# A change to a kernel

A Trainium2 kernel in Tile for eight cores. Each change is traced through the code before it is run; then its result is given, and at the end why.

## The inputs

From the reference program:

~~~python
kernel_name = 'mk_hybrid_d1_jaxref_r8_e53c9d'
~~~

The reference program's inputs, by name, type and shape, before any split over the cores:

~~~text
L0_attn_a_x: bfloat16 [32, 256, 128]
L0_attn_a_W_qkva: bfloat16 [384, 128]
L0_attn_a_gamma: bfloat16 [128]
L0_attn_b_wq: bfloat16 [128, 128]
L0_attn_b_wk: bfloat16 [128, 128]
L0_attn_b_wv: bfloat16 [128, 128]
L0_attn_b_wo: bfloat16 [128, 128]
L0_ffn_norm_weight: bfloat16 [128]
L0_ffn_gate_w: bfloat16 [8, 128]
L0_ffn_w1: bfloat16 [8, 256, 128]
L0_ffn_b1: bfloat16 [8, 256]
L0_ffn_w2: bfloat16 [8, 128, 256]
L0_ffn_b2: bfloat16 [8, 128]
~~~

## The kernel

This version passes the check below.

~~~python
import numpy as np
from concourse import mybir
import concourse.bass as bass
from concourse.masks import make_identity
F32 = mybir.dt.float32
BF16 = mybir.dt.bfloat16
OP = mybir.AluOpType
AF = mybir.ActivationFunctionType
AX = mybir.AxisListType
P = 128
NB = 4
NE = 8
L = P - 1
ISSUE = {"sem": 0.17}
BONUS = {"p": 140, ("a0", 0): 150, ("f0", 0): 120, ("a0", 2): 90, ("b0", 0): 80, ("b0", 1): 75, ("f0", 2): 70,
         ("b0", 2): 60, ("b0", 3): 55, ("f1", 0): 40, ("f1", 2): 30, ("f1", 3): 20, "g": 200}
def _split(side):
    res, grp = [], None
    for tok in side.replace("(", " ( ").replace(")", " ) ").split():
        if tok == "(":
            grp = []
        elif tok == ")":
            res.append(grp)
            grp = None
        elif grp is not None:
            grp.append(tok)
        else:
            res.append(tok)
    return res
def _rearrange(arr, pattern, **sizes):
    left, right = (_split(x) for x in pattern.split("->"))
    dims = dict(sizes)
    names, shape = [], []
    for ax, n in zip(left, arr.shape):
        grp = ax if isinstance(ax, list) else [ax]
        known = 1
        for g in grp:
            if g in dims:
                known *= dims[g]
        for g in grp:
            if g not in dims:
                dims[g] = n // known
        names += grp
        shape += [dims[g] for g in grp]
    arr = arr.reshape(shape)
    flat = [g for ax in right for g in (ax if isinstance(ax, list) else [ax])]
    arr = arr.transpose([names.index(g) for g in flat])
    out = []
    for ax in right:
        n = 1
        for g in (ax if isinstance(ax, list) else [ax]):
            n *= dims[g]
        out.append(n)
    return arr.reshape(out)
class View:
    def __init__(self, tile, chain, ids):
        self.tile, self.chain, self.ids = tile, chain, ids
    def __getitem__(self, idx):
        return View(self.tile, self.chain + [("get", (idx,), {})], self.ids[idx])
    def rearrange(self, pattern, **sizes):
        return View(self.tile, self.chain + [("rearrange", (pattern,), sizes)], _rearrange(self.ids, pattern, **sizes))
    def broadcast_to(self, shape):
        return View(self.tile, self.chain + [("broadcast_to", (shape,), {})], np.broadcast_to(self.ids, shape))
    def unsqueeze(self, axis):
        return View(self.tile, self.chain + [("unsqueeze", (axis,), {})], np.expand_dims(self.ids, axis))
    def real(self):
        cur = self.tile.get()
        for how, args, kw in self.chain:
            cur = cur[args[0]] if how == "get" else getattr(cur, how)(*args, **kw)
        return cur
    def cols(self):
        return int(np.prod(self.ids.shape[1:]))
class Lazy:
    queues, group = {}, ""
    def __init__(self, pool, shape, dtype, key=None, nbufs=1, ready=0.0, **kw):
        self.pool, self.shape, self.dtype, self.key, self.bufs, self.kw = pool, shape, dtype, key, nbufs, kw
        self.tile, self.todo, self.slot, self.free_at = None, 0, key is None, 0.0
        if key is not None:
            self.queue = Lazy.queues.setdefault((key, Lazy.group if key[1] == "mm" else Lazy.group[0]), [])
            self.queue.append(self)
        n = int(np.prod(shape[1:]))
        self.ids = np.broadcast_to(np.arange(n).reshape([1] + list(shape[1:])), shape)
        self.writer = [None] * n
        self.readers = [[] for _ in range(n)]
        self.ready = ready
        self.last_pe = None
    def get(self):
        if self.tile is None:
            self.tile = self.pool.tile(self.shape, self.dtype, **self.kw)
        return self.tile
    def __getitem__(self, idx):
        return View(self, [("get", (idx,), {})], self.ids[idx])
class LazyPool:
    def __init__(self, pool, bufs, psum=False):
        self.pool, self.bufs, self.psum = pool, bufs, psum
    def tile(self, shape, dtype, tag=None, bufs=None, name=None, ready=0.0):
        kw = {"name": name}
        if tag is not None:
            kw["tag"] = tag
            if bufs is not None:
                kw["bufs"] = bufs
        t = Lazy(self.pool, shape, dtype, key=None if tag is None else (id(self.pool), tag),
                 nbufs=bufs or self.bufs, ready=ready, **kw)
        t.psum = self.psum
        return t
class Op:
    __slots__ = ("eng", "emit", "cost", "lat", "preds", "succs", "tiles", "prio", "end", "left", "table", "num", "bonus")
class Plan:
    bonus = 0
    def __init__(self):
        self.ops = []
    def add(self, eng, emit, cost, lat, reads, writes, table=None):
        op = Op()
        op.eng, op.emit, op.cost, op.lat, op.table = eng, emit, cost, lat, table
        op.bonus = Plan.bonus
        op.preds, op.succs, op.tiles, op.end, op.num = set(), [], [], None, len(self.ops)
        seen = set()
        for views, wr in ((reads, False), (writes, True)):
            for v in views:
                t = v.tile
                if id(t) not in seen:
                    seen.add(id(t))
                    op.tiles.append(t)
                    t.todo += 1
                for i in np.unique(v.ids[0]):
                    if t.writer[i] is not None:
                        op.preds.add(t.writer[i])
                    if wr:
                        op.preds.update(t.readers[i])
        for views, wr in ((reads, False), (writes, True)):
            for v in views:
                t = v.tile
                for i in np.unique(v.ids[0]):
                    if wr:
                        t.writer[i] = op
                        t.readers[i] = []
                    else:
                        t.readers[i].append(op)
        if eng == "PE":
            t = writes[0].tile
            if t.last_pe is not None:
                op.preds.add(t.last_pe)
            if t.last_pe is None or t.kw["name"] != "ot":
                t.last_pe = op
        op.preds.discard(op)
        for p in op.preds:
            p.succs.append(op)
        self.ops.append(op)
        return op
    def run(self):
        for op in reversed(self.ops):
            op.prio = op.cost + op.lat + max((s.prio for s in op.succs), default=0.0)
        for op in self.ops:
            op.prio += op.bonus
        live, freed = {}, {}
        eng_free, table = {}, [None]
        ready = [o for o in self.ops if not o.preds]
        for o in self.ops:
            o.left = len(o.preds)
        n = 0
        def start(o):
            t = eng_free.get(o.eng, 0.0)
            for p in o.preds:
                same = p.eng == o.eng
                t = max(t, p.end + (0.0 if same and o.eng == "PE" else 0.1 if same else p.lat))
            need = {}
            for tile in o.tiles:
                t = max(t, tile.ready)
                if not tile.slot:
                    if tile.queue[0] is not tile:
                        return None
                    need.setdefault(tile.key, []).append(tile)
            for key, tiles in need.items():
                spare = tiles[0].bufs - live.get(key, 0)
                fr = freed.get(key, [])
                short = len(tiles) - spare
                if short > 0:
                    return None
                used_fresh = tiles[0].bufs - live.get(key, 0) - len(fr)
                for i in range(max(0, len(tiles) - used_fresh)):
                    t = max(t, sorted(fr)[i] + 0.1)
            return t
        while ready:
            cand = []
            for o in ready:
                t = start(o)
                if t is not None:
                    cand.append((t, o))
            assert cand, "no buffer slots left"
            t0 = min(c[0] for c in cand)
            near = [c for c in cand if c[0] <= t0 + 0.02]
            t, o = max(near, key=lambda c: (c[1].prio, -c[1].num))
            for t2, o2 in cand:
                if o2.eng == o.eng and o2.prio > o.prio and t2 < t + min(0.6 * o.cost, 0.4):
                    t, o = t2, o2
            cost = o.cost
            if o.table is not None and o.table != table[0]:
                cost += 1.28
                table[0] = o.table
            o.end = t + cost
            eng_free[o.eng] = o.end
            for tile in o.tiles:
                if not tile.slot:
                    tile.slot = True
                    tile.queue.pop(0)
                    live[tile.key] = live.get(tile.key, 0) + 1
                    fr = freed.get(tile.key, [])
                    if live[tile.key] + len(fr) > tile.bufs:
                        fr.remove(min(fr))
                tile.todo -= 1
                tile.free_at = max(tile.free_at, o.end)
                if tile.todo == 0 and tile.key is not None:
                    live[tile.key] -= 1
                    freed.setdefault(tile.key, []).append(tile.free_at)
            o.emit()
            n += 1
            ready.remove(o)
            for s in o.succs:
                s.left -= 1
                if s.left == 0:
                    ready.append(s)
        assert n == len(self.ops)
        print('PLAN', max(o.end for o in self.ops), {e: round(sum(o.cost for o in self.ops if o.eng == e), 1) for e in ('PE', 'ACT', 'DVE', 'POOL')})
def _cost(eng, method, out, ins_, kw):
    n = out.cols()
    ptrs = sum(1 for k in ("scalar1", "scalar2", "scalar", "bias", "scale") if isinstance(kw.get(k), View))
    if eng == "PE":
        cols = max([n] + [0]) if method == "matmul" else out.ids.shape[-1]
        return max(0.025, cols * 0.513e-3)
    wide = max([n] + [v.cols() for v in ins_ if v.tile.key is not None or True])
    if eng == "ACT":
        return 0.112 + wide * 0.715e-3 + 0.093 * ptrs
    psum = out.tile.psum or any(v.tile.psum for v in ins_)
    b16 = out.tile.dtype == BF16 and all(v.tile.dtype == BF16 for v in ins_)
    if eng == "DVE":
        if method == "tensor_tensor_scan":
            return 0.05 + n * 2.08e-3
        if method == "reciprocal":
            return 0.067 + n * 8.3e-3
        if method in ("bn_stats",):
            return 0.202
        rate = 1.04e-3
        if not psum:
            if method == "tensor_tensor":
                rate = 0.52e-3 if b16 else 1.04e-3
            elif method in ("tensor_scalar", "tensor_copy", "tensor_scalar_min", "tensor_scalar_add") and not ptrs:
                rate = 0.26e-3 if b16 else 0.52e-3
        return 0.067 + wide * rate + 0.06 * ptrs
    if kw.get("op") == OP.pow:
        return 0.3 + 0.17 * n
    if method == "tensor_tensor":
        return 0.08 + n * 2.0e-3
    if method == "tensor_scalar":
        return 0.1 + n * (2.5e-3 if ptrs else 3.2e-3)
    return 0.07 + n * 1.3e-3
class Eng:
    def __init__(self, plan, name, eng):
        self.plan, self.name, self.eng = plan, name, eng
    def __getattr__(self, method):
        def call(*args, **kw):
            views = [v for v in [*args, *kw.values()] if isinstance(v, View)]
            out = kw.get("out", args[0] if args else None)
            ins_ = [v for v in views if v is not out]
            def emit():
                return getattr(self.eng, method)(*[a.real() if isinstance(a, View) else a for a in args],
                                                 **{k: v.real() if isinstance(v, View) else v for k, v in kw.items()})
            table = {AF.Exp: "exp", AF.Gelu: "gelu"}.get(kw.get("func")) if self.name == "ACT" else None
            return self.plan.add(self.name, emit, _cost(self.name, method, out, ins_, kw), ISSUE["sem"], ins_, [out], table)
        return call
class Queue:
    def __init__(self, plan, name, eng):
        self.plan, self.name, self.eng = plan, name, eng
    def dma_start(self, out, in_):
        reads = [in_] if isinstance(in_, View) else []
        writes = [out] if isinstance(out, View) else []
        def emit():
            self.eng.dma_start(out=out.real() if writes else out, in_=in_.real() if reads else in_)
        self.plan.add(self.name, emit, 0.56, 1.9, reads, writes)
def input_shard_spec():
    return {"L0_attn_a_x": (("core_a", "core_b", "hbm"), None, None)}
def kernel(tc, ins, outs):
    nc = tc.nc
    out = outs[0]
    x_d = ins["L0_attn_a_x"]
    plan = Plan()
    V, S, G, PE = (Eng(plan, n, e) for n, e in (("DVE", nc.vector), ("ACT", nc.scalar), ("POOL", nc.gpsimd), ("PE", nc.tensor)))
    SP = Queue(plan, "SP", nc.sync)
    from contextlib import ExitStack
    with ExitStack() as es:
        const = LazyPool(es.enter_context(tc.sbuf_pool(name="const", bufs=1)), 1, False)
        work = LazyPool(es.enter_context(tc.sbuf_pool(name="work", bufs=1)), 1, False)
        hpool = LazyPool(es.enter_context(tc.sbuf_pool(name="hpool", bufs=6)), 6, False)
        ps = LazyPool(es.enter_context(tc.psum_pool(name="ps", bufs=4)), 4, True)
        psh = LazyPool(es.enter_context(tc.psum_pool(name="psh", bufs=2)), 2, True)
        psa = LazyPool(es.enter_context(tc.psum_pool(name="psa", bufs=2)), 2, True)
        x_tok = const.tile([P, NB, 2, P], BF16, name="x_tok", ready=2.6)
        xf = x_d[:, :, :].rearrange("b (p c) d -> p b (c d)", c=2)
        nc.sync.dma_start(out=x_tok[:, 0:2].rearrange("p b c d -> p b (c d)").real(), in_=xf[:, 0:2])
        wqkva = const.tile([P, 3, P], BF16, name="wqkva", ready=3.4)
        nc.scalar.dma_start(out=wqkva[:].real(), in_=ins["L0_attn_a_W_qkva"].ap().rearrange("(k p) d -> p k d", p=P))
        gam = const.tile([1, P], BF16, name="gam", ready=3.5)
        nc.sync.dma_start(out=gam[:].real(), in_=ins["L0_attn_a_gamma"].ap().unsqueeze(0))
        nc.sync.dma_start(out=x_tok[:, 2:4].rearrange("p b c d -> p b (c d)").real(), in_=xf[:, 2:4])
        nwb = const.tile([P, P], BF16, name="nwb", ready=3.8)
        nc.scalar.dma_start(out=nwb[:].real(), in_=ins["L0_ffn_norm_weight"].ap().unsqueeze(0).broadcast_to([P, P]))
        w1 = const.tile([P, NE, 2, P], BF16, name="w1", ready=6.0)
        w1v = ins["L0_ffn_w1"].ap().rearrange("e (p k) d -> p e (k d)", k=2)
        for g in range(2):
            nc.scalar.dma_start(out=w1[:, 4 * g:4 * g + 4].rearrange("p e k d -> p e (k d)").real(), in_=w1v[:, 4 * g:4 * g + 4])
        gate = const.tile([NE, P], BF16, name="gate", ready=5.5)
        nc.sync.dma_start(out=gate[:].real(), in_=ins["L0_ffn_gate_w"][:, :])
        b1 = const.tile([NE, 2 * P], BF16, name="b1", ready=6.0)
        nc.sync.dma_start(out=b1[:].real(), in_=ins["L0_ffn_b1"][:, :])
        w2 = const.tile([P, NE, 2 * P], BF16, name="w2", ready=8.0)
        nc.sync.dma_start(out=w2[:].real(), in_=ins["L0_ffn_w2"].ap().rearrange("e p f -> p e f"))
        b2 = const.tile([NE, P], BF16, name="b2", ready=6.5)
        nc.scalar.dma_start(out=b2[:].real(), in_=ins["L0_ffn_b2"][:, :])
        wb = const.tile([P, 3, P], BF16, name="wb", ready=8.5)
        for i, k in enumerate(("wq", "wk", "wv")):
            nc.sync.dma_start(out=wb[:, i].real(), in_=ins["L0_attn_b_" + k][:, :])
        wo = const.tile([P, P], BF16, name="wo", ready=8.8)
        nc.sync.dma_start(out=wo[:].real(), in_=ins["L0_attn_b_wo"].ap().rearrange("(h e) d -> e h d", e=8))
        ident = const.tile([P, P], BF16, name="ident")
        ident.ready = 2.0
        make_identity(nc, ident[:].real())
        mhalf = const.tile([P, 4], F32, name="mhalf")
        G.memset(mhalf[:], -0.5)
        triu = const.tile([P, P], BF16, name="triu")
        striu = const.tile([P, P], BF16, name="striu")
        ones = const.tile([P, P], BF16, name="ones")
        xnf = const.tile([P, NB, 2, P], BF16, name="xnf")
        G.memset(xnf[:, :, :, L:P], 1.0)
        gamma = const.tile([P, 1], F32, name="gamma")
        gateT = const.tile([P, 2, NE], BF16, name="gateT")
        waT = const.tile([P, 3, P], BF16, name="waT")
        w1s = const.tile([P, NE, 2, P], BF16, name="w1s")
        w1T = const.tile([P, 16, P], BF16, name="w1T")
        w2T = const.tile([P, 16, P], BF16, name="w2T")
        b2h = const.tile([NE, P], BF16, name="b2h")
        wbp = const.tile([P, 3, 8, 16], BF16, name="wbp")
        wbp_qk = wbp[:, 0:2].rearrange("p k d h -> p (k d h)")
        wbp_v = wbp[:, 2].rearrange("p d h -> p (d h)")
        def prep_a():
            Plan.bonus = BONUS["p"]
            Lazy.group = "p"
            sm_ps = ps.tile([P, 1], BF16, tag="mm", name="sm_ps")
            PE.transpose(sm_ps[:], gam[:], ident[0:1, 0:1])
            V.tensor_copy(out=gamma[:], in_=sm_ps[:])
            wa_ps = psh.tile([P, 3, P], BF16, tag="hp", name="wa_ps")
            for k in range(3):
                PE.transpose(wa_ps[:, k], wqkva[:, k], ident[:])
            V.tensor_scalar(out=waT[:], in0=wa_ps[:], scalar1=gamma[:], scalar2=None, op0=OP.mult)
        def prep_gate():
            Plan.bonus = BONUS["p"]
            Lazy.group = "p"
            gn = const.tile([NE, P], F32, name="gn")
            G.tensor_tensor(out=gn[:], in0=gate[:], in1=nwb[0:NE, :], op=OP.mult)
            gs = const.tile([NE, P], F32, name="gs")
            G.tensor_tensor(out=gs[:], in0=gn[:], in1=gn[:, L:P].broadcast_to([NE, P]), op=OP.subtract)
            hi = const.tile([NE, 2, P], BF16, name="hi")
            G.tensor_copy(out=hi[:, 0], in_=gs[:])
            G.tensor_tensor(out=hi[:, 1], in0=gs[:], in1=hi[:, 0], op=OP.subtract)
            g_ps = ps.tile([P, 2, NE], BF16, tag="mm", name="g_ps")
            for k in range(2):
                PE.transpose(g_ps[:, k], hi[:, k], ident[0:NE, 0:NE])
            V.tensor_copy(out=gateT[:], in_=g_ps[:])
        def prep_w1():
            Plan.bonus = BONUS["p"]
            Lazy.group = "p"
            b_ps = ps.tile([P, 2, NE], BF16, tag="mm", name="b_ps")
            for k in range(2):
                PE.transpose(b_ps[:, k], b1[:, k::2], ident[0:NE, 0:NE])
            for g in range(4):
                es_ = slice(2 * g, 2 * g + 2)
                wn = work.tile([P, 2, 2, P], F32, tag="wn", bufs=2, name="wn")
                G.tensor_tensor(out=wn[:].rearrange("p e k d -> p (e k) d"),
                                in0=w1[:, es_].rearrange("p e k d -> p (e k) d"),
                                in1=nwb[:].unsqueeze(1).broadcast_to([P, 4, P]), op=OP.mult)
                V.tensor_tensor(out=w1s[:, es_].rearrange("p e k d -> p (e k) d"),
                                in0=wn[:].rearrange("p e k d -> p (e k) d"),
                                in1=wn[:, :, :, L:P].rearrange("p e k d -> p (e k) d").broadcast_to([P, 4, P]),
                                op=OP.subtract)
                V.tensor_copy(out=w1s[:, es_, :, L:P].rearrange("p e k d -> p e (k d)"),
                              in_=b_ps[:, :, es_].rearrange("p k e -> p e k"))
                t = psh.tile([P, 4, P], BF16, tag="hp", name="w1p")
                for k in range(4):
                    PE.transpose(t[:, k], w1s[:, 2 * g + k // 2, k % 2], ident[:])
                S.copy(out=w1T[:, g * 4:(g + 1) * 4], in_=t[:])
        def prep_w2():
            Plan.bonus = BONUS["p"]
            Lazy.group = "p"
            for g in range(2):
                t = psh.tile([P, 8, P], BF16, tag="hp", name="w2p")
                for k in range(8):
                    i = g * 8 + k
                    PE.transpose(t[:, k], w2[:, i // 2, i % 2::2], ident[:])
                S.mul(out=w2T[:, g * 8:(g + 1) * 8], in_=t[:], mul=0.5)
            G.tensor_scalar(out=b2h[:], in0=b2[:], scalar1=0.5, scalar2=None, op0=OP.mult)
        def prep_b():
            Plan.bonus = BONUS["p"]
            Lazy.group = "p"
            G.memset(ones[:], 1.0)
            G.affine_select(out=triu[:], in_=ones[:], compare_op=OP.is_ge, fill=0.0, base=0,
                            pattern=[[1, P]], channel_multiplier=-1)
            G.affine_select(out=striu[:], in_=ones[:], compare_op=OP.is_gt, fill=0.0, base=0,
                            pattern=[[1, P]], channel_multiplier=-1)
            G.tensor_copy(out=wbp[:], in_=wb[:].rearrange("p k (h d) -> p k d h", d=8))
        xs = [None] * NB
        def sl2(b):
            return f"{b // 2}"
        def norm(bs, kind):
            n = 2 * len(bs)
            hh = kind + str(bs[0] % 2 if kind == "b" else bs[0])
            st = work.tile([P, 4, 6], F32, tag="st" + hh, name="st")
            mv = work.tile([P, 4, 2], F32, tag="mv" + hh, name="mv")
            src = [xs[b][:, c] if kind != "a" else x_tok[:, b, c] for b in bs for c in range(2)]
            for c in range(n):
                V.bn_stats(out=st[:, c], in_=src[c])
            for c in range(n):
                V.bn_aggr(out=mv[:, c], in_=st[:, c])
            ve = work.tile([P, 4], F32, tag="ve" + hh, name="ve")
            var = mv[:, 0:n, 1]
            if kind == "a":
                V.tensor_scalar(out=ve[:, 0:n], in0=var, scalar1=1e-24 * 1e-5 / P, scalar2=None, op0=OP.max)
            elif kind == "f":
                V.tensor_scalar(out=ve[:, 0:n], in0=var, scalar1=1.0 + 1e-6, scalar2=1e-11, op0=OP.mult, op1=OP.add)
            else:
                V.tensor_scalar(out=ve[:, 0:n], in0=var, scalar1=1e-5, scalar2=None, op0=OP.add)
            rs = work.tile([P, 4], F32, tag="rs" + hh, name="rs")
            rsi = G.tensor_tensor(out=rs[:, 0:n], in0=ve[:, 0:n], in1=mhalf[:, 0:n], op=OP.pow)
            if kind == "f":
                xn = xnf[:, bs[0]:bs[0] + len(bs)].rearrange("p b c d -> p (b c) d")
                w = L
            else:
                xt = work.tile([P, 4, P], BF16, tag="xn" + hh, name="xn")
                xn = xt[:, 0:n]
                w = P
            for c in range(n):
                V.tensor_scalar(out=xn[:, c, 0:w], in0=src[c][:, 0:w], scalar1=mv[:, c, 0:1], scalar2=rs[:, c:c + 1],
                                op0=OP.subtract, op1=OP.mult)
            tp = ps.tile([P, 4, P], BF16, tag="mm", name="tp")
            for c in range(n):
                PE.transpose(tp[:, c], xn[:, c], ident[:])
            xT = work.tile([P, 4 * P], BF16, tag="xT" + hh, name="xT")
            if kind == "a":
                for b in range(len(bs)):
                    S.copy(out=xT[:, b * 256:(b + 1) * 256].rearrange("p (t c) -> p t c", c=2),
                           in_=tp[:, 2 * b:2 * b + 2].rearrange("p c t -> p t c"))
            else:
                E = S.copy if kind == "b" else V.tensor_copy
                E(out=xT[:, 0:n * P], in_=tp[:, 0:n].rearrange("p c t -> p (c t)"))
            if kind != "f":
                return xT
            base = work.tile([P, 4, P], F32, tag="base" + hh, name="base")
            if True:
                vl = work.tile([P, 4], F32, tag="vl" + hh, name="vl")
                G.tensor_scalar(out=vl[:, 0:n], in0=var, scalar1=1e-5, scalar2=None, op0=OP.add)
                rl = work.tile([P, 4], F32, tag="rl" + hh, name="rl")
                G.tensor_tensor(out=rl[:, 0:n], in0=vl[:, 0:n], in1=mhalf[:, 0:n], op=OP.pow)
                mr = work.tile([P, 4], F32, tag="mr" + hh, name="mr")
                G.tensor_tensor(out=mr[:, 0:n], in0=mv[:, 0:n, 0], in1=rl[:, 0:n], op=OP.mult)
                G.tensor_scalar(out=mr[:, 0:n], in0=mr[:, 0:n], scalar1=-1.0, scalar2=None, op0=OP.mult)
                G.tensor_scalar(out=rl[:, 0:n], in0=rl[:, 0:n], scalar1=1.0, scalar2=None, op0=OP.add)
                for c in range(n):
                    G.tensor_scalar(out=base[:, c], in0=src[c], scalar1=rl[:, c:c + 1], scalar2=mr[:, c:c + 1],
                                    op0=OP.mult, op1=OP.add)
            return xT, base
        def stage_a(bs):
            Plan.bonus = BONUS["a" + "0", bs[0]]
            Lazy.group = "a%d" % len(plan.ops)
            nb = len(bs)
            hh = str(bs[0])
            T = nb * 256
            xT = norm(bs, "a")
            if bs[0] == 0:
                prep_a()
                Lazy.group = "a0"
                Plan.bonus = BONUS["a0", 0]
            mm = []
            for k in (2, 1, 0):
                t = ps.tile([P, 512], F32, tag="mm", name=f"a{k}")
                PE.matmul(t[:, 0:T], lhsT=waT[:, k], rhs=xT[:, 0:T], start=True, stop=True)
                mm.append(t)
            a, kv, q = mm
            th = work.tile([P, 512], F32, tag="th" + hh, name="th")
            S.activation(out=th[:, 0:T], in_=a[:, 0:T], func=AF.Tanh, scale=0.5)
            V.tensor_scalar(out=th[:, 0:T], in0=th[:, 0:T], scalar1=0.5, scalar2=0.5, op0=OP.mult, op1=OP.add)
            y = work.tile([P, 512], F32, tag="y" + hh, name="y")
            qy = work.tile([P, 512], BF16, tag="qy" + hh, name="qy")
            qv = qy[:].rearrange("d (b t c) -> d b c t", b=2, c=2)
            r = ps.tile([P, 2, 2, P], F32, tag="mm", name="ra")
            for b in range(nb):
                sl = slice(b * 256, (b + 1) * 256)
                V.tensor_tensor_scan(out=y[:, sl], data0=th[:, sl], data1=kv[:, sl], initial=0.0,
                                     op0=OP.mult, op1=OP.add)
                V.tensor_tensor(out=qy[:, sl], in0=q[:, sl], in1=y[:, sl], op=OP.mult)
                for c in range(2):
                    PE.matmul(r[:, b, c], lhsT=qv[:, b, c], rhs=ident[:], start=True, stop=True)
            x1 = work.tile([P, 2, 2, P], F32, tag="x1" + hh, name="x1")
            V.tensor_tensor(out=x1[:, 0:nb], in0=r[:, 0:nb], in1=x_tok[:, bs[0]:bs[0] + nb], op=OP.add)
            for i, b in enumerate(bs):
                xs[b] = x1[:, i]
        def stage_f(bs, last):
            Plan.bonus = BONUS["f" + str(int(last)), bs[0]]
            Lazy.group = "f%d" % len(plan.ops)
            nb = len(bs)
            n = 2 * nb
            T = n * P
            hh = str(bs[0])
            tT, base = norm(bs, "f")
            lg = ps.tile([P, 4, NE], F32, tag="mm", name="lg")
            for c in range(n):
                for k in range(2):
                    PE.matmul(lg[:, c], lhsT=tT[:, c * P:(c + 1) * P], rhs=gateT[:, k], start=(k == 0), stop=(k == 1))
            g = work.tile([P, 4, NE], F32, tag="g" + hh, name="g")
            V.tensor_copy(out=g[:, 0:n], in_=lg[:, 0:n])
            mx = work.tile([P, 4, NE], F32, tag="mx" + hh, name="mx")
            for c in range(n):
                V.max(out=mx[:, c], in_=g[:, c])
            hm = work.tile([P, 4, 1], F32, tag="hm" + hh, name="hm")
            V.tensor_tensor(out=hm[:, 0:n], in0=mx[:, 0:n, 0:1], in1=mx[:, 0:n, 1:2], op=OP.add)
            d = work.tile([P, 4, NE], F32, tag="d" + hh, name="d")
            V.scalar_tensor_tensor(out=d[:, 0:n], in0=hm[:, 0:n].broadcast_to([P, n, NE]), scalar=-0.5, in1=g[:, 0:n],
                                   op0=OP.mult, op1=OP.add)
            S.activation(out=d[:, 0:n], in_=d[:, 0:n], func=AF.Tanh)
            mk = work.tile([P, 4, NE], F32, tag="mk" + hh, name="mk")
            V.tensor_tensor(out=mk[:, 0:n], in0=g[:, 0:n], in1=mx[:, 0:n, 1:2].broadcast_to([P, n, NE]), op=OP.is_ge)
            c2 = work.tile([P, 4, NE], BF16, tag="c2" + hh, name="c2")
            V.scalar_tensor_tensor(out=c2[:, 0:n], in0=d[:, 0:n], scalar=1.0, in1=mk[:, 0:n], op0=OP.add, op1=OP.mult)
            ct_ps = ps.tile([NE, 4, P], BF16, tag="mm", name="ct_ps")
            for c in range(n):
                PE.transpose(ct_ps[:, c], c2[:, c], ident[:])
            cT = work.tile([NE, 4 * P], BF16, tag="cT" + hh, name="cT")
            V.tensor_copy(out=cT[:, 0:T], in_=ct_ps[:, 0:n].rearrange("e c t -> e (c t)"))
            cb = work.tile([P, NE, T], BF16, tag=f"cb{hh}_{nb}", name="cb")
            for e in range(NE):
                SP.dma_start(out=cb[:, e], in_=cT[e:e + 1, 0:T].unsqueeze(1).broadcast_to([1, P, T]))
            acc = psa.tile([P, 2, 2, P], F32, tag="acc", name="acc")
            accf = acc[:].rearrange("p b c d -> p (b c) d")
            for c in range(n):
                PE.matmul(accf[:, c], lhsT=cT[:, c * P:(c + 1) * P], rhs=b2h[:], start=(c == 0), stop=False,
                          skip_group_check=True)
            for e in range(NE):
                hb = hpool.tile([P, 2, T], BF16, tag=f"hb{nb}", bufs=7, name="hb")
                if nb == 2:
                    for k in range(2):
                        hp = psh.tile([P, 512], F32, tag="hp", name="hp")
                        PE.matmul(hp[:], lhsT=w1T[:, 2 * e + k], rhs=tT[:, 0:T], start=True, stop=True)
                        S.activation(out=hb[:, k], in_=hp[:], func=AF.Gelu)
                else:
                    hp = psh.tile([P, 2, 256], F32, tag="hp", name="hp")
                    for k in range(2):
                        PE.matmul(hp[:, k], lhsT=w1T[:, 2 * e + k], rhs=tT[:, 0:T], start=True, stop=True)
                    S.activation(out=hb[:], in_=hp[:], func=AF.Gelu)
                hc = hpool.tile([P, 2, T], BF16, tag=f"hc{nb}", bufs=5, name="hc")
                if e in (1, 4):
                    for k in range(nb):
                        if nb == 2:
                            G.tensor_tensor(out=hc[:, k], in0=hb[:, k], in1=cb[:, e], op=OP.mult)
                        else:
                            G.tensor_tensor(out=hc[:], in0=hb[:], in1=cb[:, e:e + 1].broadcast_to([P, 2, T]), op=OP.mult)
                else:
                    V.tensor_tensor(out=hc[:], in0=hb[:], in1=cb[:, e:e + 1].broadcast_to([P, 2, T]), op=OP.mult)
                for c in range(n):
                    for k in range(2):
                        PE.matmul(accf[:, c], lhsT=hc[:, k, c * P:(c + 1) * P], rhs=w2T[:, 2 * e + k],
                                  start=False, stop=(e == NE - 1 and k == 1), skip_group_check=True)
            if last:
                x2 = const.tile([P, 2, 2, P], BF16, name=f"xo{bs[0]}")
            else:
                x2 = work.tile([P, 2, 2, P], F32, tag="x2" + hh, name="x2")
            V.tensor_tensor(out=x2[:, 0:nb], in0=acc[:, 0:nb], in1=base[:, 0:n].rearrange("p (b c) d -> p b c d", c=2),
                            op=OP.add)
            for i, b in enumerate(bs):
                xs[b] = x2[:, i]
            return x2
        pair = {}
        def stage_b(b):
            Plan.bonus = BONUS["b" + "0", b]
            Lazy.group = "b%d" % len(plan.ops)
            hh = str(b % 2)
            src = xs[b]
            xT = norm([b], "b")
            qk = work.tile([P, 2, 2, P], BF16, tag="qk" + hh, name="qk")
            vv = work.tile([P, 2, P], BF16, tag="vv" + hh, name="vv")
            ex = work.tile([P, 2, 2, P], BF16, tag="ex" + hh, name="ex")
            t = ps.tile([P, 2, 2, P], F32, tag="mm", name="qkp")
            for c in range(2):
                PE.matmul(t[:, c].rearrange("p k f -> p (k f)"), lhsT=xT[:, c * P:(c + 1) * P],
                          rhs=wbp_qk, start=True, stop=True)
            S.activation(out=ex[:], in_=t[:], func=AF.Exp)
            vp = ps.tile([P, 2, P], F32, tag="mm", name="vp")
            for c in range(2):
                PE.matmul(vp[:, c], lhsT=xT[:, c * P:(c + 1) * P], rhs=wbp_v, start=True, stop=True)
            S.copy(out=vv[:], in_=vp[:])
            V.tensor_scalar_min(out=ex[:], in0=ex[:], scalar1=1.0)
            V.scalar_tensor_tensor(out=qk[:], in0=t[:], scalar=1.0, in1=ex[:], op0=OP.add, op1=OP.max)
            z = ps.tile([P, 2, P], F32, tag="mm", name="z")
            for c in range(2):
                PE.matmul(z[:, c], lhsT=triu[:], rhs=qk[:, 0, 1], start=True, stop=False)
                PE.matmul(z[:, c], lhsT=(striu, triu)[c][:], rhs=qk[:, 1, 1], start=False, stop=True)
            kvs = []
            for c in range(2):
                kv = work.tile([P, 8, 8, 16], BF16, tag="kv" + hh, bufs=2, name="kv")
                parts = ((V, 0, 8),) if c == 0 else ((V, 0, 4), (G, 4, 8))
                for E, lo, hi in parts:
                    n = hi - lo
                    E.tensor_tensor(
                        out=kv[:, lo:hi],
                        in0=qk[:, c, 1, lo * 16:hi * 16].rearrange("p (d h) -> p d h", d=n).unsqueeze(2)
                            .broadcast_to([P, n, 8, 16]),
                        in1=vv[:, c].rearrange("p (e h) -> p e h", e=8).unsqueeze(1).broadcast_to([P, n, 8, 16]),
                        op=OP.mult)
                kvs.append(kv)
            pz = work.tile([P, 2, P], F32, tag="pz" + hh, name="pz")
            V.tensor_tensor(out=pz[:], in0=z[:], in1=qk[:, :, 0], op=OP.mult)
            den = work.tile([P, 2, 16], F32, tag="den" + hh, name="den")
            V.tensor_reduce(out=den[:], in_=pz[:].rearrange("p c (d h) -> p c h d", d=8), axis=AX.X, op=OP.add)
            V.tensor_scalar_add(out=den[:], in0=den[:], scalar1=1e-6)
            V.reciprocal(out=den[:], in_=den[:])
            qn = work.tile([P, 2, 8, 16], BF16, tag="qn" + hh, name="qn")
            V.tensor_tensor(out=qn[:], in0=qk[:, :, 0].rearrange("p c (d h) -> p c d h", d=8),
                            in1=den[:].unsqueeze(2).broadcast_to([P, 2, 8, 16]), op=OP.mult)
            if b % 2 == 0:
                pair["ot"] = psa.tile([P, 2, 2, P], F32, tag="acc", name="ot")
            ot = pair["ot"][:, b % 2]
            for c in range(2):
                pr = work.tile([P, 8, P], BF16, tag="pr" + hh, bufs=2, name="pr")
                for u in range(2):
                    cu = ps.tile([P, 4, P], F32, tag="mm", name="cu")
                    cuf = cu[:].rearrange("p d f -> p (d f)")
                    us = slice(4 * u, 4 * u + 4)
                    PE.matmul(cuf, lhsT=triu[:], rhs=kvs[0][:, us].rearrange("p d e h -> p (d e h)"),
                              start=True, stop=False)
                    PE.matmul(cuf, lhsT=(striu, triu)[c][:], rhs=kvs[1][:, us].rearrange("p d e h -> p (d e h)"),
                              start=False, stop=True)
                    src_cu = cu[:].rearrange("p d (e h) -> p d e h", e=8)
                    if u == 1:
                        cs = work.tile([P, 4, P], BF16, tag="cs" + hh, name="cs")
                        S.copy(out=cs[:], in_=cu[:])
                        src_cu = cs[:].rearrange("p d (e h) -> p d e h", e=8)
                    V.tensor_tensor(
                        out=pr[:, us].rearrange("p d (e h) -> p d e h", e=8),
                        in0=src_cu,
                        in1=qn[:, c, us].unsqueeze(2).broadcast_to([P, 4, 8, 16]),
                        op=OP.mult)
                    for d in range(4 * u, 4 * u + 4):
                        PE.matmul(ot[:, c], lhsT=pr[:, d], rhs=ident[:], start=(b % 2 == 0 and c == 0 and d == 0),
                                  stop=(d == 7), skip_group_check=True)
            oT = work.tile([P, 2 * P], BF16, tag="oT" + hh, name="oT")
            S.copy(out=oT[:], in_=ot.rearrange("p c t -> p (c t)"))
            r = ps.tile([P, 2, P], F32, tag="mm", name="rb")
            for c in range(2):
                PE.matmul(r[:, c], lhsT=oT[:, c * P:(c + 1) * P], rhs=wo[:], start=True, stop=True)
            x3 = work.tile([P, 2, P], F32, tag="x3" + str(b), name="x3")
            V.tensor_tensor(out=x3[:], in0=r[:], in1=src[:], op=OP.add)
            xs[b] = x3
        of = out[:, :, :].rearrange("(r b) (p c) d -> p r b (c d)", b=NB, c=2)
        def gather(xo, bs):
            Plan.bonus = BONUS["g"]
            n = len(bs)
            every = const.tile([P, 8, n * 2 * P], BF16, name=f"every{bs[0]}")
            def send():
                dst = every[:].real()
                with tc.collective(replica_groups=[list(range(8))], shared_outs=[dst], sems=1) as cc:
                    (recv,) = cc.sems
                    inc = cc.remote_dma_broadcast_einops(dst, xo[:, 0:n].rearrange("p b c d -> p (b c d)").real(),
                                                         remote_sem=recv, repeat="R p f -> S p R f")
                    cc.wait_inc(recv, inc, acquire=[dst])
            plan.add("POOL", send, 0.5, 5.0, [xo[:, 0:n]], [every[:]])
            ev = every[:].rearrange("p r (b f) -> p r b f", b=n)
            for i, b in enumerate(bs):
                SP.dma_start(out=of[:, :, b], in_=ev[:, :, i])
        Lazy.queues.clear()
        Lazy.group = "a"
        stage_a([0, 1])
        prep_gate()
        prep_w1()
        prep_w2()
        stage_f([0, 1], False)
        stage_a([2, 3])
        prep_b()
        stage_b(0)
        stage_b(1)
        stage_f([2, 3], False)
        stage_b(2)
        stage_b(3)
        xo0 = stage_f([0, 1], True)
        xo2 = stage_f([2], True)
        xo3 = stage_f([3], True)
        gather(xo0, [0, 1])
        gather(xo2, [2])
        gather(xo3, [3])
        with tc.manual_schedule():
            plan.run()
~~~

## The check

Each version is built for the chip and then run in the instruction-level simulator with its race detector on. The run must end, and the outputs must be finite and agree with the reference within bounds. A version can fail by a data race, a semaphore race, a deadlock, NaN or inf, wrong values, a read of memory that it has not written, or a refusal by the build. The simulator fills memory that was never written with NaN and refuses most reads of bytes that still belong to an earlier tile. Tile gives a tile its slot at its first write; tiles of one tag take their slots in the order in which the code first writes them, while other ready work may be reordered; a deadlock over slots is found when the kernel is built.

## Change 1, to the kernel above

~~~diff
--- before.py
+++ after.py
@@ -1,6 +1,7 @@
 import numpy as np
 from concourse import mybir
-import concourse.bass as bass
+from concourse.kernels.custom_comms.operand import DstId, remote_transfer
+from concourse.libnrt import PhysicalAddress, get_dma_mask_from_physical, logical_to_physical_core_id
 from concourse.masks import make_identity
 F32 = mybir.dt.float32
 BF16 = mybir.dt.bfloat16
@@ -656,21 +657,33 @@
             V.tensor_tensor(out=x3[:], in0=r[:], in1=src[:], op=OP.add)
             xs[b] = x3
         of = out[:, :, :].rearrange("(r b) (p c) d -> p r b (c d)", b=NB, c=2)
-        def gather(xo, bs):
+        coll, everies = {}, []
+        def gather(g, xo, bs):
             Plan.bonus = BONUS["g"]
             n = len(bs)
-            every = const.tile([P, 8, n * 2 * P], BF16, name=f"every{bs[0]}")
+            every = const.tile([P, 8, n, 2 * P], BF16, name=f"every{bs[0]}")
+            everies.append(every)
             def send():
-                dst = every[:].real()
-                with tc.collective(replica_groups=[list(range(8))], shared_outs=[dst], sems=1) as cc:
-                    (recv,) = cc.sems
-                    inc = cc.remote_dma_broadcast_einops(dst, xo[:, 0:n].rearrange("p b c d -> p (b c d)").real(),
-                                                         remote_sem=recv, repeat="R p f -> S p R f")
-                    cc.wait_inc(recv, inc, acquire=[dst])
-            plan.add("POOL", send, 0.5, 5.0, [xo[:, 0:n]], [every[:]])
-            ev = every[:].rearrange("p r (b f) -> p r b f", b=n)
+                cc, dst, src = coll["cc"], every[:].real(), xo[:, 0:n].rearrange("p b c d -> p (b c d)").real()
+                sem = cc.sems[g]
+                for arm in tc.SwitchCoreId([mybir.EngineType.Pool], n=256):
+                    rank = arm.logical % 8
+                    phys = [logical_to_physical_core_id(arm.logical - rank + r, arm.node_id_4 & 1, trn_type="TRN2")
+                            for r in range(8)]
+                    masks = [get_dma_mask_from_physical(p, phys[0]) for p in phys]
+                    if rank == 0:
+                        if g == 0:
+                            cc.wait_entry_barrier(synchronizes=[dst])
+                        cc.wait_inc(sem, sum(bin(m).count("1") for m in masks[1:]), acquire=[dst])
+                    else:
+                        pa = PhysicalAddress.from_phys(phys[0])
+                        cc.remote_dma_fused([remote_transfer(
+                            dst_ids=[DstId(rid=pa.rid, pnc=pa.pnc)], dma_engine_mask=masks[rank], remote_sem=sem.sem,
+                            src=src, dst=every[:, rank].rearrange("p b f -> p (b f)").real())])
+            plan.add("POOL", send, 1.0, 4.0, [xo[:, 0:n]], [every[:]])
             for i, b in enumerate(bs):
-                SP.dma_start(out=of[:, :, b], in_=ev[:, :, i])
+                SP.dma_start(out=of[:, 0, b], in_=xo[:, i].rearrange("p c d -> p (c d)"))
+                SP.dma_start(out=of[:, 1:8, b], in_=every[:, 1:8, i])
         Lazy.queues.clear()
         Lazy.group = "a"
         stage_a([0, 1])
@@ -688,8 +701,10 @@
         xo0 = stage_f([0, 1], True)
         xo2 = stage_f([2], True)
         xo3 = stage_f([3], True)
-        gather(xo0, [0, 1])
-        gather(xo2, [2])
-        gather(xo3, [3])
-        with tc.manual_schedule():
+        gather(0, xo0, [0, 1])
+        gather(1, xo2, [2])
+        gather(2, xo3, [3])
+        shared = [t[:].real() for t in everies]
+        with tc.manual_schedule(), tc.collective(replica_groups=[list(range(8))], shared_outs=shared, sems=3) as cc:
+            coll["cc"] = cc
             plan.run()
~~~

### Trace

1. The hunks in order.
- Imports: `bass` goes; `DstId`, `remote_transfer`, `PhysicalAddress`, `get_dma_mask_from_physical` and `logical_to_physical_core_id` come in.
- `gather` takes an index `g`. `every` changes from `[P, 8, n*2*P]` to `[P, 8, n, 2*P]` and is appended to `everies`.
- `send` becomes eight-way rank code on the Pool queue. Rank 0 waits on `cc.sems[g]`; ranks 1 to 7 send `xo` into `every[:, rank]` on `phys[0]`. The broadcast is removed.
- Output: `of[:, 0, b]` now comes from `xo`, and `of[:, 1:8, b]` from `every[:, 1:8, i]`.
- Tail: one collective with three semaphores and three shared buffers surrounds `plan.run()`.

2. Is the removed `bass` import still needed? The file uses `mybir`, `make_identity`, `nc` and `tc`; no `bass.` expression is printed outside the import line. `mybir.EngineType.Pool` comes from an import that remains. Closed.

3. Shapes, first trip: `g=0`, `bs=[0, 1]`, `n=2`. `every` is `[128, 8, 2, 256]` bf16, 8192 bytes per partition. The source `xo[:, 0:2]` flattens to `[128, 512]`, and `every[:, rank]` flattens to `[128, 512]`, so each side is 1024 bytes per partition. For `g=1` and `g=2`, `n=1`: both sides are `[128, 256]`, and `every` takes 4096 bytes. The total is 16384 bytes per partition, the same as before the change, so space does not grow.

4. Output shapes. `of` has axes p, r, b and (c d). `of[:, 0, b]` is `[128, 256]` against `xo[:, i]` of `[128, 2, 128]`, flattened to 256. `of[:, 1:8, b]` is `[128, 7, 256]` against `every[:, 1:8, i]`, also `[128, 7, 256]`. For `bs=[2]`, `i=0` and `b=2`; for `bs=[3]`, `b=3`. Every block of `of` is covered once: rank slot 0 by one DMA and slots 1 to 7 by another, with no overlap. Both are bf16 copies on SP with no cast, and legal there.

5. Does the `xo` read precede its write? `stage_f(..., True)` writes `x2[:, 0:nb]` on DVE. `SP.dma_start` registers `xo` as a read, so the plan puts it later, and Tile tracks the real access. For `xo2`, only `[:, 0:1]` is written and only index 0 is read. The send also reads `xo`; two reads do not conflict, and the tile is in `const`, with nothing rewriting it. Closed.

6. Semaphore count on rank 0. `masks[r]` is computed for core r against `phys[0]`. The wait asks for `sum(bin(m).count("1") for m in masks[1:])`. Sender r uses `dma_engine_mask=masks[rank]`, derived from its own list by the same expression. The Trainium skill states that each participating SDMA engine posts a strongly ordered +1 after its data. With one increment per mask bit, seven senders give exactly that sum, for rank 1, a middle rank 4 and rank 7 alike. Each `g` has its own semaphore, so a later send cannot fill an earlier wait. Each sender writes its own slot `every[:, rank]`, so the seven writes are disjoint.

7. Can the new Pool wait deadlock? Rank 0's Pool waits inside `g=0`, perhaps before later Pool work such as the `hc` products of the next `stage_f`. Ranks 1 to 7 send without any data from rank 0; nothing in their arms waits for a message that rank 0 sends after its own wait. If a send needs rank 0's ready signal, the collective is entered around `plan.run()`, and `cc.wait_entry_barrier` on rank 0 stands only at `g == 0`. The scheduled order is `g` 0, 1 and 2 if the plan follows data readiness. `xo2` or `xo3` might be ready before `xo0`, and then rank 0's entry-barrier wait would follow another `wait_inc`; that still leaves no cycle. The internals of `wait_entry_barrier` and `remote_dma_fused` are not printed.

8. Could a peer write into rank 0 too early? `every` has no tag and its own name, and sits in a one-buffer `const` pool. `shared` makes the tiles before the collective. No earlier code on rank 0 touches those bytes, and the read of `every` on SP follows `wait_inc(..., acquire=[dst])`. On rank 0, slots 1 to 7 are therefore landed before they are copied out. Slot 0 of `every` is never written, and it is never read either. Rank 0's output is complete.

9. What do ranks 1 to 7 read? The two `SP.dma_start` lines stand outside the rank arms, so all cores run them. The old broadcast filled `every` on every core. Now the only destination is `DstId(rid=pa.rid, pnc=pa.pnc)` with `pa` from `phys[0]`. On rank 3, for instance, the arm takes `else`, sends to rank 0, and nothing writes its local `every`. The plan op declares `[every[:]]` as written, but that declaration only orders the plan.

10. Following rank 3 on: `SP.dma_start(out=of[:, 1:8, b], in_=every[:, 1:8, i])` copies never-written SBUF, which the simulator holds as NaN. `of[:, 0, b]` receives rank 3's own shard in rank 0's place. This repeats for b = 0, 1, 2 and 3 and for seven ranks. Correcting the tail of step 8: only rank 0's `out` is complete; the other seven hold NaN in seven eighths of the tensor.

11. Does anything make those outputs irrelevant? No printed line gives an output shard rule or says whose `out` is compared. The code behaves as though only core 0 counts, since slot 0 is filled from the local `xo` on every rank. If only core 0 is compared and NaN in an unread copy is not flagged, step 10 does no harm.

12. Weighing. Shapes, the semaphore sum, slots, queue waits and space close for rank 0. The remaining finding is certain on every schedule: seven cores copy unwritten bytes to their outputs. Whether it counts hangs on an unprinted line. The forecast is NaN in an output, with a substantial chance of passing if only core 0's result is taken; the access then carrying the risk would be rank 0's read of `every[:, 1:8]`, closed by `cc.wait_inc`.

Verdict before the run: it produces NaN or inf (chance of passing: 46 in 100).

### Result

The version read memory that it had not written, or went out of bounds.

~~~text
concourse.bass_interp.WorkerFailure: Worker process crashed during simulation: 8 (exit code 1)
Worker 8 raised RuntimeError: Attempt to read data for sbuf tensor every0_143 (id: 18) accessed memory that's uninitialized
~~~

## Trying a fix

Steps 9 and 10 found it: every0_143 is the `every0` tile of the `g=0` call, and only core `phys[0]` receives it. Worker 8 is likely the core of rank 7. The same copy repeats for `every2` and `every3`, so the sender arm needs a local fill for each.

~~~diff
--- before.py
+++ after.py
@@ -681,4 +681,5 @@
                             dst_ids=[DstId(rid=pa.rid, pnc=pa.pnc)], dma_engine_mask=masks[rank], remote_sem=sem.sem,
                             src=src, dst=every[:, rank].rearrange("p b f -> p (b f)").real())])
+                        nc.gpsimd.memset(dst, 0.0)
             plan.add("POOL", send, 1.0, 4.0, [xo[:, 0:n]], [every[:]])
             for i, b in enumerate(bs):
~~~

Each sender fills its own `every` on Pool before the join, and Tile orders the later SP read after that write. No peer writes there, since all transfers go to `phys[0]`; rank 0 takes the other arm. Counts and space stay unchanged. The risks are a refusal of a local write to a shared buffer, and a comparison that includes the outputs of ranks 1 to 7, which would then hold zeros. Chance of passing: 66 in 100.

The patched version passed the check.

The run confirms that a local write before the SP reads ends the refusal; the patched version was not run on a chip. It only quiets the check: ranks 1 to 7 still put their own shard in slot 0, now with zeros elsewhere. "needs a local fill" is too strong: running both output copies only on rank 0 is another place to mend. Rank 7 for worker 8 is a guess.

## Why change 1 failed

The simulator, as the check says, fills memory that was never written with NaN, and here it refused the read itself. The op's `[every[:]]` only orders the plan. A sender's arm announces no count; the join pads it to rank 0's, so its later read does not hang, but padding brings no data. Before the change the broadcast filled the tile on every core.

On a chip those ranks would likely only copy stale bytes to outputs nobody uses.

The trace in hindsight. The real cause was found, in steps 9 and 10, but the predicted manner of failure was not.

Step 10, "the other seven hold NaN in seven eighths of the tensor", and step 12, "NaN in an output": the simulator refused the read, so the run ended before any output was compared.

Step 7, "Rank 0's Pool waits inside `g=0`": by default `wait_inc` executes nothing and holds no engine; later accesses of the `acquire` buffers wait.

Step 6 took one increment per mask bit, which is not printed; the patched version keeps that sum and passes. Step 11's doubt is likely settled: zeros on seven ranks pass, so their outputs evidently do not decide the comparison.

To carry over. When a broadcast to all cores becomes a send to one, check that every read of the receive buffer that still runs on the other cores has a write before it that still reaches that core, local or from a peer.
